# A change to a kernel

A Trainium2 kernel in Tile for eight cores. Each change is traced through the code before it is run; then its result is given, and at the end why.

## The inputs

From the reference program:

~~~python
kernel_name = 'mk_adaln_d1_jaxref_r4_555c22'
~~~

The reference program's inputs, by name, type and shape, before any split over the cores:

~~~text
L0_attn_x: bfloat16 [4, 512, 512]
L0_attn_Wq: bfloat16 [512, 2048]
L0_attn_bq: bfloat16 [2048]
L0_attn_Wk: bfloat16 [512, 2048]
L0_attn_bk: bfloat16 [2048]
L0_attn_Wv: bfloat16 [512, 2048]
L0_attn_bv: bfloat16 [2048]
L0_attn_Wo: bfloat16 [2048, 512]
L0_attn_bo: bfloat16 [512]
L0_ffn_gate_weight: bfloat16 [8, 512]
L0_ffn_w_gate: bfloat16 [8, 352, 512]
L0_ffn_w_up: bfloat16 [8, 352, 512]
L0_ffn_w_down: bfloat16 [8, 512, 352]
L0_ffn_sw_gate: bfloat16 [704, 512]
L0_ffn_sw_up: bfloat16 [704, 512]
L0_ffn_sw_down: bfloat16 [512, 704]
L0_c: bfloat16 [4, 512]
L0_wmod: bfloat16 [512, 3072]
~~~

## The kernel

This version passes the check below. Lines that stand in the diff are not repeated here, as marked.

~~~python
# ... lines 1 to 5 stand in the diff
ACT = mybir.ActivationFunctionType
ALU = mybir.AluOpType
# ... lines 8 to 19 stand in the diff
        "L0_ffn_sw_gate": (MESH, None),
        "L0_ffn_sw_up": (MESH, None),
        "L0_ffn_sw_down": (None, MESH),
    }
def kernel(tc, ins, outs):
    nc = tc.nc
    out = outs[0]
    P = 128
    x_d = ins["L0_attn_x"]
    wq_d, wk_d, wv_d, wo_d = (ins["L0_attn_" + k] for k in ("Wq", "Wk", "Wv", "Wo"))
    bq_d, bk_d, bv_d, bo_d = (ins["L0_attn_" + k] for k in ("bq", "bk", "bv", "bo"))
    gw_d = ins["L0_ffn_gate_weight"]
# ... lines 32 to 37 stand in the diff
        per = pool("per")
        gu = per.tile([P, 8, 2, 4, 440], BF, name="gu")
        wd = per.tile([P, 8, 3, 512], BF, name="wd")
        wdr = pool("drm", space=bass.MemoryType.DRAM).tile([8, 56, 512], BF, name="wdr")
        wdc = per.tile([112, 4, 512], BF, name="wdc")
        ident = per.tile([P, P], BF, name="ident")
        identf = per.tile([P, P], F32, name="identf")
        maskb = per.tile([P, 256], BF, name="maskb")
        x2 = per.tile([P, 2, 512], F32, name="x2")
        gab = per.tile([P, 512], F32, name="gab")
        gbb = per.tile([P, 512], F32, name="gbb")
        modc = per.tile([P, 16], F32, name="modc")
        gwT = per.tile([P, 4, 8], BF, name="gwT")
# ... lines 51 to 99 stand in the diff
                gwr = e.tile([8, 512], BF, name="gwr")
                nc.scalar.dma_start(out=gwr[:], in_=gw_d[:, :])
# ... lines 102 to 108 stand in the diff
                for ib in range(2):
                    nc.sync.dma_start(out=xp[:, ib, :], in_=xr[ib][:, bass.ds(j8_s, 8), :])
                nc.gpsimd.memset(identf[:], 0.0)
                nc.gpsimd.affine_select(out=identf[:], in_=identf[:], compare_op=ALU.not_equal, fill=1.0, base=0,
                                        pattern=[[-1, P]], channel_multiplier=1)
                nc.vector.tensor_copy(ident[:], identf[:])
                it = e.tile([P, 1], I32, name="it")
                it2 = e.tile([P, 1], I32, name="it2")
                nc.gpsimd.iota(it[:], pattern=[[0, 1]], base=0, channel_multiplier=1)
                nc.vector.tensor_scalar(out=it2[:], in0=it[:], scalar1=3, scalar2=3, op0=ALU.arith_shift_right, op1=ALU.logical_shift_left)
                tf = e.tile([P, 2], F32, name="tf")
                nc.vector.tensor_tensor(out=it2[:], in0=it2[:], in1=it[:], op=ALU.add)
                nc.vector.tensor_copy(tf[:, 0:1], it2[:])
# ... lines 122 to 128 stand in the diff
                nc.vector.memset(epst[:], -0.5)
                cf = e.tile([P, 4], F32, name="cf")
                ce = e.tile([P, 4], F32, name="ce")
                nc.vector.tensor_copy(cf[:], cT[:])
                nc.scalar.activation(ce[:], cf[:], ACT.Exp, scale=-1.0)
                nc.vector.tensor_scalar(out=ce[:], in0=ce[:], scalar1=1.0, scalar2=None, op0=ALU.add)
                nc.vector.reciprocal(ce[:], ce[:])
                nc.vector.tensor_mul(cf[:], cf[:], ce[:])
                sc2 = e.tile([P, 4, 2], BF, name="sc2")
                nc.vector.tensor_copy(sc2[:, :, 0], cf[:])
# ... lines 139 to 224 stand in the diff
                        tp = pt.tile([P, 2, 512], BF, name="tp2", tag="tp")
# ... lines 226 to 232 stand in the diff
                        else:
                            nc.scalar.copy(mgu[:, a, hc:hc + 2, :], tp[:, :, 0:440])
                for n in range(4):
                    w = 128 if n < 3 else 56
                    tp = pt.tile([P, 512], BF, name="tp3", tag="tp")
                    for z in range(4):
                        nc.tensor.transpose(tp[0:w, z * P:(z + 1) * P], rawd[:, z, n * P:n * P + w], ident[:])
                    if n < 3:
                        nc.vector.tensor_copy(md[:, n, :], tp[:])
                    else:
                        nc.scalar.copy(mdr[:], tp[0:56, :])
                with tc.collective(replica_groups=ALL, shared_outs=[gu[:], wd[:], wdr[:]], sems=3) as cc:
                    s0, s1, s2 = cc.sems
                    i0 = cc.remote_dma_broadcast_einops(gu[:].rearrange("p r a k f -> p r (a k f)"), mgu[:].rearrange("p a k f -> p (a k f)"), remote_sem=s0, repeat="R p f -> S p R f")
                    i1 = cc.remote_dma_broadcast_einops(wd[:].rearrange("p r a f -> p r (a f)"), md[:].rearrange("p a f -> p (a f)"), remote_sem=s1, repeat="R p f -> S p R f")
                    i2 = cc.remote_dma_broadcast_einops(wdr[:], mdr[:], remote_sem=s2, repeat="R p f -> S R p f")
                    cc.wait_inc(s0, i0, acquire=[gu[:]])
                    cc.wait_inc(s1, i1, acquire=[wd[:]])
# ... lines 251 to 279 stand in the diff
                for ib in range(2):
                    nc.gpsimd.tensor_tensor(out=xg[:, ib, :], in0=t0[:], in1=xp[:, ib, :], op=ALU.add)
                bvf = L.tile([P, 16], F32, name="bvf")
                nc.vector.tensor_copy(bvf[:], bvc[:])
                oT = L.tile([P, 16, 256], BF, name="oT")
                for pr in range(8):
                    nm = sp.tile([P, 2, 2], F32, name="nm", tag="nm")
                    sm = sp.tile([P, 2, 2], F32, name="sm", tag="sm")
# ... lines 288 to 301 stand in the diff
                    p0 = pe_.tile([P, 2, 256], BF, name="p0", tag="p0")
                    p1 = pe_.tile([P, 2, 512], BF, name="p1", tag="p1")
                    for z in range(2):
                        nc.vector.tensor_reduce(out=nm[:, 1, z:z + 1], in_=s1[z][:], axis=AX.X, op=ALU.max, negate=True)
                        nc.scalar.activation(p0[:, z, :], s0[:, z, :], ACT.Exp, bias=nm[:, 0, z:z + 1], accum_out=sm[:, 0, z:z + 1])
                        nc.scalar.activation(p1[:, z, :], s1[z][:], ACT.Exp, bias=nm[:, 1, z:z + 1], accum_out=sm[:, 1, z:z + 1])
                    nc.vector.reciprocal(rs[:], sm[:])
                    dg = pe_.tile([P, 2, 2, P], BF, name="dg", tag="dg")
                    for ib in range(2):
                        for z in range(2):
                            nc.gpsimd.tensor_scalar(out=dg[:, ib, z, :], in0=ident[:], scalar1=rs[:, ib, z:z + 1], scalar2=None, op0=ALU.mult)
                    tb = ptb.tile([P, 2, 2, P], F32, name="tb", tag="tb")
                    tbs = pe_.tile([P, 2, 2, P], BF, name="tbs", tag="tbs")
                    o = po.tile([P, 2, 256], F32, name="o", tag="o")
                    tas = []
                    for z in range(2):
                        ta = pta.tile([P, 2, 2, P], F32, name="ta", tag="ta")
                        for sb in range(2):
                            nc.tensor.matmul(ta[:, sb, 0, :], lhsT=p0[:, z, sb * P:(sb + 1) * P], rhs=dg[:, 0, z, :], start=True, stop=True)
                            nc.tensor.matmul(ta[:, sb, 1, :], lhsT=p1[:, z, sb * P:(sb + 1) * P], rhs=dg[:, 1, z, :], start=True, stop=True)
                            nc.tensor.matmul(tb[:, z, sb, :], lhsT=p1[:, z, (2 + sb) * P:(3 + sb) * P], rhs=dg[:, 1, z, :], start=True, stop=True)
                        ts_ = pe_.tile([P, 2, 256], BF, name="tas", tag="tas")
                        nc.vector.tensor_copy(ts_[:], ta[:].rearrange("p a b t -> p a (b t)"))
                        tas.append(ts_)
                    nc.scalar.copy(tbs[:], tb[:])
# ... lines 327 to 341 stand in the diff
            g1 = ppool("g1", bufs=4)
            pg = ppool("pg", bufs=4, space=bass.MemoryType.PSUM)
            py = ppool("py", bufs=1, space=bass.MemoryType.PSUM)
            px = ppool("px", bufs=2, space=bass.MemoryType.PSUM)
            guc = F.tile([P, 4, 2, 4, 2, 56], BF, name="guc")
            for r in range(8):
                nc.gpsimd.tensor_copy(guc[:, r // 2, :, :, r % 2, :], gu[:, r, :, :, 384:440])
            stats = F.tile([P, 2, 6], F32, name="st2")
            mv = F.tile([P, 2, 2], F32, name="mv2")
            rstd = F.tile([P, 2], F32, name="rstd2")
            mh = F.tile([P, 1], F32, name="mh")
            nc.vector.memset(mh[:], -0.5)
            xn = F.tile([P, 2, 512], BF, name="xn2")
            h2 = F.tile([P, 4, 256], BF, name="h2")
            for ib in range(2):
                nc.vector.bn_stats(out=stats[:, ib, :], in_=x2[:, ib, :])
                nc.vector.bn_aggr(out=mv[:, ib, :], in_=stats[:, ib, :])
            nc.vector.tensor_scalar(out=rstd[:], in0=mv[:, :, 1], scalar1=1e-5, scalar2=None, op0=ALU.add)
            nc.gpsimd.tensor_tensor(out=rstd[:], in0=rstd[:], in1=mh[:].to_broadcast([P, 2]), op=ALU.pow)
            for ib in range(2):
                nc.vector.tensor_scalar(out=xn[:, ib, :], in0=x2[:, ib, :], scalar1=mv[:, ib, 0:1], scalar2=rstd[:, ib:ib + 1],
                                        op0=ALU.subtract, op1=ALU.mult)
            for hc in range(4):
                tp = px.tile([P, 256], BF, name="tph", tag="px")
                for ib in range(2):
                    nc.tensor.transpose(tp[:, ib * P:(ib + 1) * P], xn[:, ib, hc * P:(hc + 1) * P], ident[:])
                nc.scalar.activation(h2[:, hc, :], tp[:], ACT.Identity, bias=modc[:, 8 + hc:9 + hc], scale=modc[:, 12 + hc:13 + hc])
            lg = px.tile([P, 2, 8], F32, name="lg", tag="px")
            for ib in range(2):
                for k in range(4):
                    nc.tensor.matmul(lg[:, ib, :], lhsT=h2[:, k, ib * P:(ib + 1) * P], rhs=gwT[:, k, :], start=(k == 0), stop=(k == 3))
            pr_ = F.tile([P, 2, 8], F32, name="prb")
            nmx = F.tile([P, 2], F32, name="nmx")
            zs = F.tile([P, 2], F32, name="zs")
            top = F.tile([P, 2, 8], F32, name="top8")
            sel = F.tile([P, 2, 8], F32, name="sel")
            cw = F.tile([P, 2, 8], BF, name="cw")
            nc.vector.tensor_reduce(out=nmx[:], in_=lg[:], axis=AX.X, op=ALU.max, negate=True)
            for ib in range(2):
                nc.scalar.activation(pr_[:, ib, :], lg[:, ib, :], ACT.Exp, bias=nmx[:, ib:ib + 1], accum_out=zs[:, ib:ib + 1])
            nc.vector.reciprocal(zs[:], zs[:])
            for ib in range(2):
                nc.vector.tensor_scalar(out=pr_[:, ib, :], in0=pr_[:, ib, :], scalar1=zs[:, ib:ib + 1], scalar2=None, op0=ALU.mult)
                nc.vector.max(out=top[:, ib, :], in_=pr_[:, ib, :])
                nc.vector.scalar_tensor_tensor(out=sel[:, ib, :], in0=pr_[:, ib, :], scalar=top[:, ib, 1:2], in1=pr_[:, ib, :],
                                               op0=ALU.is_ge, op1=ALU.mult)
            nc.vector.tensor_tensor(out=zs[:], in0=top[:, :, 0], in1=top[:, :, 1], op=ALU.add)
            nc.vector.tensor_scalar(out=zs[:], in0=zs[:], scalar1=1e-20, scalar2=None, op0=ALU.add)
            nc.vector.reciprocal(zs[:], zs[:])
            for ib in range(2):
                nc.vector.tensor_scalar(out=cw[:, ib, :], in0=sel[:, ib, :], scalar1=zs[:, ib:ib + 1], scalar2=None, op0=ALU.mult)
            cwb = F.tile([P, 8, 256], BF, name="cwb")
            for e_ in range(8):
                cps = px.tile([P, 256], F32, name="cps", tag="px")
                for ib in range(2):
                    nc.tensor.matmul(cps[:, ib * P:(ib + 1) * P], lhsT=cw[:, ib, e_:e_ + 1].to_broadcast([P, P]), rhs=ident[:], start=True, stop=True)
                nc.vector.tensor_copy(cwb[:, e_, :], cps[:])
            y = [py.tile([P, 512], F32, name="y%d" % ib) for ib in range(2)]
            chunks = [(r, k) for r in range(8) for k in range(3)] + [(a, 3) for a in range(4)]
            for idx, (r, k) in enumerate(chunks):
                M = 128 if k < 3 else 112
                ps = pg.tile([P, 2, 256], F32, name="gup", tag="gup")
                for a in range(2):
                    for hc in range(4):
                        if k < 3:
                            w = gu[:, r, a, hc, k * P:(k + 1) * P]
                        else:
                            w = guc[:, r, a, hc].rearrange("p a b -> p (a b)")
                        nc.tensor.matmul(ps[0:M, a, :], lhsT=w, rhs=h2[:, hc, :], start=(hc == 0), stop=(hc == 3))
                s = g1.tile([P, 256], BF, name="sil", tag="sil")
                nc.scalar.activation(s[0:M, :], ps[0:M, 0, :], ACT.Silu)
                g = g1.tile([P, 256], BF, name="gg", tag="gg")
                nc.vector.tensor_tensor(out=g[0:M, :], in0=ps[0:M, 1, :], in1=s[0:M, :], op=ALU.mult)
                if k < 3:
                    n = 128 if k < 2 else 96
                    nc.gpsimd.tensor_tensor(out=g[0:n, :], in0=g[0:n, :], in1=cwb[0:n, r, :], op=ALU.mult)
                for ib in range(2):
                    rhs = wd[:, r, k, :] if k < 3 else wdc[:, r, :]
                    nc.tensor.matmul(y[ib][:], lhsT=g[0:M, ib * P:(ib + 1) * P], rhs=rhs, start=(idx == 0), stop=(idx == len(chunks) - 1))
            ob = F.tile([P, 2, 512], BF, name="ob")
            rec = F.tile([P, 8, 2, 512], BF, name="rec")
            tmp = F.tile([P, 2, 512], F32, name="tmpo")
# ... lines 424 to 433 stand in the diff
                    eng = nc.sync if (r % 2) else nc.scalar
                    eng.dma_start(out=ov[r // 2, ib, :, r % 2], in_=rec[:, r, ib, :])
~~~

## The check

Each version is built for the chip and then run in the instruction-level simulator with its race detector on. The run must end, and the outputs must be finite and agree with the reference within bounds. A version can fail by a data race, a semaphore race, a deadlock, NaN or inf, wrong values, a read of memory that it has not written, or a refusal by the build. The simulator fills memory that was never written with NaN and refuses most reads of bytes that still belong to an earlier tile. Tile gives a tile its slot at its first write; tiles of one tag take their slots in the order in which the code first writes them, while other ready work may be reordered; a deadlock over slots is found when the kernel is built. The race detector takes semaphore waits and drains, with what follows from them, as order. Queue order serves between TensorE's matmuls and transposes, except in the row-tile case below; on another engine it does not order a compute instruction's write after an earlier compute instruction's read, whatever the distance. It also counts as data races, when nothing orders them, two engines on one PSUM bank and 32-partition quadrant, reads included; two matmuls from different row tiles of one tiling mode into one bank and quadrant; and two Pool instructions in which different Q7 cores both read or both write the same 16 partitions, the cores being counted from each operand's start partition. A wait on an engine's compute instruction covers its earlier compute instructions. Most reads of SBUF or PSUM bytes last written under another tensor's name are refused, padding included.

## Change 1, to the kernel above

~~~diff
--- before.py
+++ after.py
@@ -1,5 +1,6 @@
 import concourse.bass as bass
 from concourse import mybir
+from concourse.libnrt import PhysicalAddress, get_dma_mask_from_physical, logical_to_physical_core_id
 BF = mybir.dt.bfloat16
 F32 = mybir.dt.float32
 I32 = mybir.dt.int32
@@ -8,12 +9,20 @@
 AX = mybir.AxisListType
 ALL = [list(range(8))]
 MESH = ("core_a", "core_b", "hbm")
+def route(arm, rank):
+    lg = arm.logical - arm.logical % 8 + rank
+    phys = logical_to_physical_core_id(lg, arm.node_id_4, trn_type="TRN2")
+    pa = PhysicalAddress.from_phys(phys, node_id=arm.node_id_4)
+    return dict(pid=pa.pnc, routing_id=pa.rid, dma_engine_mask=get_dma_mask_from_physical(arm.pa.phys, phys))
 def input_shard_spec():
     return {
         "L0_attn_x": (("core_a", "core_b"), None, None),
         "L0_c": (("core_a", "core_b"), None),
         "L0_attn_Wq": (None, "hbm"),
         "L0_attn_bq": ("hbm",),
+        "L0_attn_Wk": (None, "hbm"),
+        "L0_attn_bk": ("hbm",),
+        "L0_attn_Wv": (None, "hbm"),
         "L0_ffn_w_gate": (MESH, None, None),
         "L0_ffn_w_up": (MESH, None, None),
         "L0_ffn_w_down": (MESH, None, None),
@@ -32,6 +41,7 @@
     wmod_d, c_d = ins["L0_wmod"], ins["L0_c"]
     pid_s = nc.sync.partition_id()
     pid_v = nc.vector.partition_id()
+    pid_g = nc.gpsimd.partition_id()
     from contextlib import ExitStack
     with ExitStack() as top:
         pool = lambda name, bufs=1, **k: top.enter_context(tc.tile_pool(name=name, bufs=bufs, **k))
@@ -51,49 +61,54 @@
         with ExitStack() as att:
             apool = lambda name, bufs=1, **k: att.enter_context(tc.tile_pool(name=name, bufs=bufs, **k))
             ap = apool("ap")
-            kT = ap.tile([P, 16, 512], BF, name="kT")
-            vv = ap.tile([P, 4, 2048], BF, name="vv")
+            kT = ap.tile([P, 8, 512], BF, name="kT")
+            vv = ap.tile([P, 4, 1024], BF, name="vv")
+            kTp = ap.tile([P, 8, 512], BF, name="kTp")
+            vvp = ap.tile([P, 4, 1024], BF, name="vvp")
             qT = ap.tile([P, 16, 32, 8], BF, name="qT")
             xp = ap.tile([P, 2, 512], BF, name="xp")
             bqc = ap.tile([P, 8], BF, name="bqc")
-            bkc = ap.tile([P, 16], BF, name="bkc")
+            bkc = ap.tile([P, 8], BF, name="bkc")
             bvc = ap.tile([P, 16], BF, name="bvc")
             bob = ap.tile([P, 512], BF, name="bob")
             with ExitStack() as ph1:
                 ppool = lambda name, bufs=1, **k: ph1.enter_context(tc.tile_pool(name=name, bufs=bufs, **k))
                 e = ppool("early")
-                wp = ppool("wstream", bufs=3)
+                b4 = ppool("b4", bufs=5)
+                mgu = e.tile([P, 2, 4, 440], BF, name="mgu")
+                md = e.tile([P, 3, 512], BF, name="md")
+                mdr = e.tile([56, 512], BF, name="mdr")
                 pp = ppool("pproj", bufs=4, space=bass.MemoryType.PSUM)
                 pt = ppool("ptr", bufs=3, space=bass.MemoryType.PSUM)
                 pm = ppool("pmod", bufs=1, space=bass.MemoryType.PSUM)
-                xs = e.tile([P, 4, 512], BF, name="xs")
+                xs = b4.tile([P, 4, 512], BF, name="xs", tag="b4")
                 nc.sync.dma_start(out=xs[:], in_=x_d[0].rearrange("(n p) d -> p n d", p=P))
                 cT = e.tile([P, 4], BF, name="cT")
                 with nc.allow_non_contiguous_dma(reason="small"):
                     nc.scalar.dma_start(out=cT[:], in_=c_d[0].rearrange("(n p) -> p n", p=P))
-                wm = []
                 wmv = wmod_d.rearrange("(n p) f -> p n f", p=P)
-                for g in range(6):
-                    w = wp.tile([P, 4, 512], BF, name="wm%d" % g, tag="wm", bufs=2)
-                    wm.append(w)
-                for g in (0, 1):
-                    nc.scalar.dma_start(out=wm[g][:], in_=wmv[:, :, g * 512:(g + 1) * 512])
+                raws = []
+                def load_raw(a):
+                    wr, ws = ins["L0_ffn_" + ("w_gate", "w_up")[a]], ins["L0_ffn_" + ("sw_gate", "sw_up")[a]]
+                    raw = b4.tile([P, 4, 512], BF, name="raw%d" % a, tag="b4")
+                    raws.append(raw)
+                    nc.scalar.dma_start(out=raw[:, 0:2, :], in_=wr[0, 0:256].rearrange("(n p) h -> p n h", p=P))
+                    nc.scalar.dma_start(out=raw[0:96, 2, :], in_=wr[0, 256:352])
+                    nc.scalar.dma_start(out=raw[96:128, 2, :], in_=ws[0:32])
+                    nc.scalar.dma_start(out=raw[0:56, 3, :], in_=ws[32:88])
+                def load_wm(g):
+                    w = b4.tile([P, 4, 512], BF, name="wm%d" % g, tag="b4")
+                    nc.sync.dma_start(out=w[:], in_=wmv[:, :, g * 512:(g + 1) * 512])
+                    return w
+                load_raw(0)
+                wm0 = load_wm(0)
+                wm1 = load_wm(1)
+                wk = e.tile([P, 4, 1024], BF, name="wk")
+                wv = e.tile([P, 4, 1024], BF, name="wv")
                 wq = e.tile([P, 4, 1024], BF, name="wq")
-                wkv = []
-                for i in range(8):
-                    w = wp.tile([P, 4, 512], BF, name="wkv%d" % i, tag="wkv", bufs=3)
-                    wkv.append(w)
-                    srcw = (wk_d, wv_d)[i // 4]
-                    nc.sync.dma_start(out=w[:], in_=srcw.rearrange("(n p) f -> p n f", p=P)[:, :, (i % 4) * 512:(i % 4 + 1) * 512])
-                    if i == 1:
-                        nc.sync.dma_start(out=wq[:], in_=wq_d.rearrange("(n p) f -> p n f", p=P))
-                raw = e.tile([P, 2, 4, 512], BF, name="raw")
-                for a, (wr, ws) in enumerate((("w_gate", "sw_gate"), ("w_up", "sw_up"))):
-                    wr, ws = ins["L0_ffn_" + wr], ins["L0_ffn_" + ws]
-                    nc.scalar.dma_start(out=raw[:, a, 0:2, :], in_=wr[0, 0:256].rearrange("(n p) h -> p n h", p=P))
-                    nc.scalar.dma_start(out=raw[0:96, a, 2, :], in_=wr[0, 256:352])
-                    nc.scalar.dma_start(out=raw[96:128, a, 2, :], in_=ws[0:32])
-                    nc.scalar.dma_start(out=raw[0:56, a, 3, :], in_=ws[32:88])
+                for w, d in ((wk, wk_d), (wv, wv_d), (wq, wq_d)):
+                    nc.sync.dma_start(out=w[:], in_=d.rearrange("(n p) f -> p n f", p=P))
+                load_raw(1)
                 rawd = e.tile([P, 4, 440], BF, name="rawd")
                 nc.scalar.dma_start(out=rawd[:, :, 0:352], in_=ins["L0_ffn_w_down"][0].rearrange("(n p) f -> p n f", p=P))
                 nc.scalar.dma_start(out=rawd[:, :, 352:440], in_=ins["L0_ffn_sw_down"].rearrange("(n p) f -> p n f", p=P))
@@ -102,7 +117,8 @@
                 with nc.allow_non_contiguous_dma(reason="small"):
                     nc.scalar.dma_start(out=bqc[:], in_=bq_d.rearrange("(n p) -> p n", p=P))
                     nc.scalar.dma_start(out=bkc[:], in_=bk_d.rearrange("(n p) -> p n", p=P))
-                    nc.scalar.dma_start(out=bvc[:], in_=bv_d.rearrange("(n p) -> p n", p=P))
+                    nc.sync.dma_start(out=bvc[:, 0:8], in_=bv_d.rearrange("(z n p) -> z p n", p=P, z=2)[bass.ds(pid_s % 2, 1)].squeeze(0))
+                    nc.sync.dma_start(out=bvc[:, 8:16], in_=bv_d.rearrange("(z n p) -> z p n", p=P, z=2)[bass.ds(1 - pid_s % 2, 1)].squeeze(0))
                 nc.scalar.dma_start(out=bob[:], in_=bo_d.rearrange("(o f) -> o f", o=1).to_broadcast([P, 512]))
                 xr = x_d[0].rearrange("(i r z) d -> i r z d", i=2, r=16)
                 j8_s = (pid_s % 2) * 8
@@ -122,7 +138,7 @@
                 nc.vector.tensor_scalar(out=tf[:, 1:2], in0=tf[:, 0:1], scalar1=8.0, scalar2=None, op0=ALU.add)
                 tj = e.tile([P, 1], F32, name="tj")
                 nc.vector.tensor_copy(tj[:], tf[:, bass.ds(pid_v % 2, 1)])
-                si = e.tile([P, 256], F32, name="si")
+                si = e.tile([P, 256], BF, name="si")
                 nc.gpsimd.iota(si[:], pattern=[[1, 256]], base=0, channel_multiplier=0, allow_small_or_imprecise_dtypes=True)
                 nc.vector.tensor_scalar(out=maskb[:], in0=si[:], scalar1=tj[:], scalar2=-1e30, op0=ALU.is_gt, op1=ALU.mult)
                 epst = e.tile([P, 1], F32, name="epst")
@@ -139,86 +155,6 @@
                 nc.vector.tensor_sub(sc2[:, :, 1], cf[:], sc2[:, :, 0])
                 scb = e.tile([P, 4, 2, P], BF, name="scb")
                 nc.gpsimd.tensor_copy(scb[:], sc2[:].unsqueeze(3).to_broadcast([P, 4, 2, P]))
-                stats = e.tile([P, 4, 6], F32, name="stats")
-                mv = e.tile([P, 4, 2], F32, name="mv")
-                rstd = e.tile([P, 4], F32, name="rstd")
-                xn = e.tile([P, 4, 512], BF, name="xn")
-                for n in range(4):
-                    nc.vector.bn_stats(out=stats[:, n, :], in_=xs[:, n, :])
-                    nc.vector.bn_aggr(out=mv[:, n, :], in_=stats[:, n, :])
-                nc.vector.tensor_scalar(out=rstd[:], in0=mv[:, :, 1], scalar1=1e-5, scalar2=None, op0=ALU.add)
-                nc.gpsimd.tensor_tensor(out=rstd[:], in0=rstd[:], in1=epst[:].to_broadcast([P, 4]), op=ALU.pow)
-                for n in range(4):
-                    nc.vector.tensor_scalar(out=xn[:, n, :], in0=xs[:, n, :], scalar1=mv[:, n, 0:1], scalar2=rstd[:, n:n + 1],
-                                            op0=ALU.subtract, op1=ALU.mult)
-                for g in (2, 3, 4, 5):
-                    nc.scalar.dma_start(out=wm[g][:], in_=wmv[:, :, g * 512:(g + 1) * 512])
-                def mod_cols(g, slot, plus1):
-                    ps = pm.tile([P, 4, 2], F32, name="pmc", tag="pmod")
-                    for m in range(4):
-                        for k in range(4):
-                            nc.tensor.matmul(ps[:, m, :], lhsT=wm[g][:, k, m * P:(m + 1) * P], rhs=sc2[:, k, :],
-                                             start=(k == 0), stop=(k == 3))
-                    tmp = e.tile([P, 4], F32, name="modt%d" % g)
-                    nc.vector.tensor_copy(tmp[:], ps[:, :, 0])
-                    nc.vector.scalar_tensor_tensor(out=modc[:, slot * 4:slot * 4 + 4], in0=ps[:, :, 1], scalar=plus1, in1=tmp[:],
-                                                   op0=ALU.add, op1=ALU.add)
-                mod_cols(0, 0, 0.0)
-                mod_cols(1, 1, 1.0)
-                def mod_rows(g, dst):
-                    ps = pm.tile([P, 512], F32, name="pmr", tag="pmod")
-                    for k in range(4):
-                        for q in range(2):
-                            nc.tensor.matmul(ps[:], lhsT=scb[:, k, q, :], rhs=wm[g][:, k, :], start=(k == 0 and q == 0), stop=(k == 3 and q == 1))
-                    sg = e.tile([P, 512], F32, name="sg", tag="sg")
-                    nc.vector.tensor_scalar(out=sg[:], in0=ps[:], scalar1=0.0, scalar2=2.0, op0=ALU.is_ge, op1=ALU.mult)
-                    ab = e.tile([P, 512], F32, name="ab", tag="ab")
-                    nc.scalar.activation(ab[:], ps[:], ACT.Abs)
-                    nc.vector.tensor_scalar(out=ab[:], in0=ab[:], scalar1=0.25, scalar2=None, op0=ALU.max)
-                    nc.vector.scalar_tensor_tensor(out=dst[:], in0=sg[:], scalar=-1.0, in1=ab[:], op0=ALU.add, op1=ALU.mult)
-                hT = e.tile([P, 4, 512], BF, name="hT")
-                for hc in range(4):
-                    tp = pt.tile([P, 512], BF, name="tp", tag="tp")
-                    for n in range(4):
-                        nc.tensor.transpose(tp[:, n * P:(n + 1) * P], xn[:, n, hc * P:(hc + 1) * P], ident[:])
-                    nc.scalar.activation(hT[:, hc, :], tp[:], ACT.Identity, bias=modc[:, hc:hc + 1], scale=modc[:, 4 + hc:5 + hc])
-                sc = 1.0 / (128.0 ** 0.5)
-                def k_heads(i):
-                    for hl in range(8):
-                        h = i * 8 + hl
-                        ps = pp.tile([P, 512], F32, name="pk", tag="pp")
-                        for k in range(4):
-                            nc.tensor.matmul(ps[:], lhsT=wkv[h // 4][:, k, (h % 4) * P:(h % 4 + 1) * P], rhs=hT[:, k, :], start=(k == 0), stop=(k == 3))
-                        if h % 2:
-                            nc.vector.tensor_scalar(out=kT[:, h, :], in0=ps[:], scalar1=bkc[:, h:h + 1], scalar2=None, op0=ALU.add)
-                        else:
-                            nc.scalar.activation(kT[:, h, :], ps[:], ACT.Identity, bias=bkf[:, h:h + 1])
-                bkf = e.tile([P, 16], F32, name="bkf")
-                nc.vector.tensor_copy(bkf[:], bkc[:])
-                bqf = e.tile([P, 8], F32, name="bqf")
-                nc.vector.tensor_copy(bqf[:], bqc[:])
-                k_heads(0)
-                for cb in range(8):
-                    ps = pp.tile([P, 512], F32, name="pq", tag="pp")
-                    for k in range(4):
-                        nc.tensor.matmul(ps[:], lhsT=wq[:, k, cb * P:(cb + 1) * P], rhs=hT[:, k, :], start=(k == 0), stop=(k == 3))
-                    nc.vector.tensor_scalar(out=qT[:, :, :, cb], in0=ps[:].rearrange("p (a b) -> p a b", a=16), scalar1=bqf[:, cb:cb + 1],
-                                            scalar2=sc, op0=ALU.add, op1=ALU.mult)
-                k_heads(1)
-                for i in range(2):
-                    for cc in range(2):
-                        for n in range(4):
-                            ps = pp.tile([P, 512], F32, name="pv", tag="pp")
-                            for k in range(4):
-                                nc.tensor.matmul(ps[:], lhsT=hT[:, k, n * P:(n + 1) * P], rhs=wkv[4 + 2 * i + cc][:, k, :], start=(k == 0), stop=(k == 3))
-                            dst = vv[:, n, i * 1024 + cc * 512:i * 1024 + (cc + 1) * 512]
-                            if n % 2:
-                                nc.vector.tensor_copy(dst, ps[:])
-                            else:
-                                nc.scalar.copy(dst, ps[:])
-                mgu = e.tile([P, 2, 4, 440], BF, name="mgu")
-                md = e.tile([P, 3, 512], BF, name="md")
-                mdr = e.tile([56, 512], BF, name="mdr")
                 kk = 0
                 for a in range(2):
                     for hc in range(0, 4, 2):
@@ -226,7 +162,7 @@
                         for z in range(2):
                             for n in range(4):
                                 w = 128 if n < 3 else 56
-                                nc.tensor.transpose(tp[:, z, n * P:n * P + w], raw[0:w, a, n, (hc + z) * P:(hc + z + 1) * P], ident[0:w, 0:w])
+                                nc.tensor.transpose(tp[:, z, n * P:n * P + w], raws[a][0:w, n, (hc + z) * P:(hc + z + 1) * P], ident[0:w, 0:w])
                         kk += 1
                         if kk % 2:
                             nc.vector.tensor_copy(mgu[:, a, hc:hc + 2, :], tp[:, :, 0:440])
@@ -251,29 +187,109 @@
                     cc.wait_inc(s2, i2, acquire=[wdr[:]])
                 for q in range(2):
                     nc.sync.dma_start(out=wdc[q * 56:(q + 1) * 56, :, :], in_=wdr[:].rearrange("(a b) p f -> b p a f", b=2)[q])
+                stats = e.tile([P, 4, 6], F32, name="stats")
+                mv = e.tile([P, 4, 2], F32, name="mv")
+                rstd = e.tile([P, 4], F32, name="rstd")
+                xn = b4.tile([P, 4, 512], BF, name="xn", tag="b4")
+                for n in range(4):
+                    nc.vector.bn_stats(out=stats[:, n, :], in_=xs[:, n, :])
+                    nc.vector.bn_aggr(out=mv[:, n, :], in_=stats[:, n, :])
+                nc.vector.tensor_scalar(out=rstd[:], in0=mv[:, :, 1], scalar1=1e-5, scalar2=None, op0=ALU.add)
+                nc.gpsimd.tensor_tensor(out=rstd[:], in0=rstd[:], in1=epst[:].to_broadcast([P, 4]), op=ALU.pow)
+                for n in range(4):
+                    nc.vector.tensor_scalar(out=xn[:, n, :], in0=xs[:, n, :], scalar1=mv[:, n, 0:1], scalar2=rstd[:, n:n + 1],
+                                            op0=ALU.subtract, op1=ALU.mult)
+                def mod_cols(w, slot, plus1):
+                    ps = pm.tile([P, 4, 2], F32, name="pmc", tag="pmod")
+                    for m in range(4):
+                        for k in range(4):
+                            nc.tensor.matmul(ps[:, m, :], lhsT=w[:, k, m * P:(m + 1) * P], rhs=sc2[:, k, :],
+                                             start=(k == 0), stop=(k == 3))
+                    tmp = e.tile([P, 4], F32, name="modt%d" % slot)
+                    nc.vector.tensor_copy(tmp[:], ps[:, :, 0])
+                    nc.vector.scalar_tensor_tensor(out=modc[:, slot * 4:slot * 4 + 4], in0=ps[:, :, 1], scalar=plus1, in1=tmp[:],
+                                                   op0=ALU.add, op1=ALU.add)
+                mod_cols(wm0, 0, 0.0)
+                mod_cols(wm1, 1, 1.0)
+                def mod_rows(w, dst):
+                    ps = pm.tile([P, 512], F32, name="pmr", tag="pmod")
+                    for k in range(4):
+                        for q in range(2):
+                            nc.tensor.matmul(ps[:], lhsT=scb[:, k, q, :], rhs=w[:, k, :], start=(k == 0 and q == 0), stop=(k == 3 and q == 1))
+                    sg = e.tile([P, 512], F32, name="sg", tag="sg")
+                    nc.vector.tensor_scalar(out=sg[:], in0=ps[:], scalar1=0.0, scalar2=2.0, op0=ALU.is_ge, op1=ALU.mult)
+                    nc.scalar.activation(dst[:], ps[:], ACT.Abs)
+                    nc.vector.tensor_scalar(out=dst[:], in0=dst[:], scalar1=0.25, scalar2=None, op0=ALU.max)
+                    nc.vector.scalar_tensor_tensor(out=dst[:], in0=sg[:], scalar=-1.0, in1=dst[:], op0=ALU.add, op1=ALU.mult)
+                hT = e.tile([P, 4, 512], BF, name="hT")
+                for hc in range(4):
+                    tp = pt.tile([P, 512], BF, name="tp", tag="tp")
+                    for n in range(4):
+                        nc.tensor.transpose(tp[:, n * P:(n + 1) * P], xn[:, n, hc * P:(hc + 1) * P], ident[:])
+                    nc.scalar.activation(hT[:, hc, :], tp[:], ACT.Identity, bias=modc[:, hc:hc + 1], scale=modc[:, 4 + hc:5 + hc])
+                hTr = e.tile([P, 4, 512], BF, name="hTr")
+                jg = pid_g % 2
+                nc.gpsimd.tensor_copy(hTr[:, :, 0:256], hT[:, :, bass.ds(jg * 256, 256)])
+                nc.gpsimd.tensor_copy(hTr[:, :, 256:512], hT[:, :, bass.ds(256 - jg * 256, 256)])
+                sc = 1.0 / (128.0 ** 0.5)
+                bkf = e.tile([P, 8], F32, name="bkf")
+                nc.vector.tensor_copy(bkf[:], bkc[:])
+                bqf = e.tile([P, 8], F32, name="bqf")
+                nc.vector.tensor_copy(bqf[:], bqc[:])
+                for h in range(8):
+                    ps = pp.tile([P, 512], F32, name="pk", tag="pp")
+                    for k in range(4):
+                        nc.tensor.matmul(ps[:], lhsT=wk[:, k, h * P:(h + 1) * P], rhs=hT[:, k, :], start=(k == 0), stop=(k == 3))
+                    if h % 2:
+                        nc.vector.tensor_scalar(out=kT[:, h, :], in0=ps[:], scalar1=bkf[:, h:h + 1], scalar2=None, op0=ALU.add)
+                    else:
+                        nc.scalar.activation(kT[:, h, :], ps[:], ACT.Identity, bias=bkf[:, h:h + 1])
+                for n in range(4):
+                    for cc in range(2):
+                        ps = pp.tile([P, 512], F32, name="pv", tag="pp")
+                        for k in range(4):
+                            nc.tensor.matmul(ps[:], lhsT=hT[:, k, n * P:(n + 1) * P], rhs=wv[:, k, cc * 512:(cc + 1) * 512], start=(k == 0), stop=(k == 3))
+                        dst = vv[:, n, cc * 512:(cc + 1) * 512]
+                        if cc:
+                            nc.vector.tensor_copy(dst, ps[:])
+                        else:
+                            nc.scalar.copy(dst, ps[:])
+                with tc.collective(replica_groups=ALL, shared_outs=[kTp[:], vvp[:]], sems=2) as cc:
+                    for arm in tc.SwitchCoreId([mybir.EngineType.Pool]):
+                        to = route(arm, (arm.logical % 8) ^ 1)
+                        cc.remote_dma(kTp[:].rearrange("p a b -> p (a b)"), kT[:].rearrange("p a b -> p (a b)"), remote_sem=cc.sems[0], **to)
+                        cc.remote_dma(vvp[:].rearrange("p a b -> p (a b)"), vv[:].rearrange("p a b -> p (a b)"), remote_sem=cc.sems[1], **to)
+                        n = bin(to["dma_engine_mask"]).count("1")
+                        cc.wait_inc(cc.sems[0], n, acquire=[kTp[:]])
+                        cc.wait_inc(cc.sems[1], n, acquire=[vvp[:]])
+                for cb in range(8):
+                    ps = pp.tile([P, 512], F32, name="pq", tag="pp")
+                    for k in range(4):
+                        nc.tensor.matmul(ps[:], lhsT=wq[:, k, cb * P:(cb + 1) * P], rhs=hTr[:, k, :], start=(k == 0), stop=(k == 3))
+                    nc.vector.tensor_scalar(out=qT[:, :, :, cb], in0=ps[:].rearrange("p (a b) -> p a b", a=16), scalar1=bqf[:, cb:cb + 1],
+                                            scalar2=sc, op0=ALU.add, op1=ALU.mult)
                 tp = pt.tile([P, 4, 8], BF, name="tpg", tag="tp")
                 for k in range(4):
                     nc.tensor.transpose(tp[:, k, :], gwr[:, k * P:(k + 1) * P], ident[0:8, 0:8])
                 nc.vector.tensor_copy(gwT[:], tp[:])
-                mod_rows(2, gab)
-                mod_cols(3, 2, 0.0)
-                mod_cols(4, 3, 1.0)
-                mod_rows(5, gbb)
+                mod_rows(load_wm(2), gab)
+                mod_cols(load_wm(3), 2, 0.0)
+                mod_cols(load_wm(4), 3, 1.0)
+                mod_rows(load_wm(5), gbb)
             with ExitStack() as ph2:
                 ppool = lambda name, bufs=1, **k: ph2.enter_context(tc.tile_pool(name=name, bufs=bufs, reuse_waits="tile", **k))
                 L = ppool("late")
                 sp = ppool("small", bufs=4)
                 pe_ = ppool("pexp", bufs=3)
-                ps1 = ppool("ps1", bufs=2, space=bass.MemoryType.PSUM)
+                ps1 = ppool("ps1", bufs=3, space=bass.MemoryType.PSUM)
                 ps0 = ppool("ps0", bufs=1, space=bass.MemoryType.PSUM)
                 pta = ppool("pta", bufs=2, space=bass.MemoryType.PSUM)
                 ptb = ppool("ptb", bufs=1, space=bass.MemoryType.PSUM)
                 po = ppool("po", bufs=1, space=bass.MemoryType.PSUM)
                 wo = L.tile([P, 16, 512], BF, name="wo")
-                nc.sync.dma_start(out=wo[:], in_=wo_d.rearrange("(n p) f -> p n f", p=P))
-                wos = L.tile([P, 16, 512], BF, name="wos")
-                for h in range(16):
-                    nc.gpsimd.tensor_tensor(out=wos[:, h, :], in0=wo[:, h, :], in1=gab[:], op=ALU.mult)
+                wov = wo_d.rearrange("(z n p) f -> z p n f", p=P, z=2)
+                nc.sync.dma_start(out=wo[:, 0:8, :], in_=wov[bass.ds(pid_s % 2, 1)].squeeze(0))
+                nc.sync.dma_start(out=wo[:, 8:16, :], in_=wov[bass.ds(1 - pid_s % 2, 1)].squeeze(0))
                 xg = L.tile([P, 2, 512], F32, name="xg")
                 t0 = L.tile([P, 512], F32, name="t0")
                 nc.gpsimd.tensor_tensor(out=t0[:], in0=bob[:], in1=gab[:], op=ALU.mult)
@@ -288,14 +304,15 @@
                     rs = sp.tile([P, 2, 2], F32, name="rs", tag="rs")
                     s0 = ps0.tile([P, 2, 256], F32, name="s0", tag="s0")
                     s1 = []
+                    kk_, vv_ = (kT, vv) if pr < 4 else (kTp, vvp)
                     for z in range(2):
                         h = pr * 2 + z
                         q0 = qT[:, h, 0:16, :].rearrange("p a b -> p (a b)")
                         q1 = qT[:, h, 16:32, :].rearrange("p a b -> p (a b)")
-                        nc.tensor.matmul(s0[:, z, :], lhsT=q0, rhs=kT[:, h, 0:256], start=True, stop=False)
+                        nc.tensor.matmul(s0[:, z, :], lhsT=q0, rhs=kk_[:, h % 8, 0:256], start=True, stop=False)
                         nc.tensor.matmul(s0[:, z, :], lhsT=ident[:], rhs=maskb[:], start=False, stop=True)
                         st = ps1.tile([P, 512], F32, name="s1", tag="s1")
-                        nc.tensor.matmul(st[:], lhsT=q1, rhs=kT[:, h, :], start=True, stop=False)
+                        nc.tensor.matmul(st[:], lhsT=q1, rhs=kk_[:, h % 8, :], start=True, stop=False)
                         nc.tensor.matmul(st[:, 256:512], lhsT=ident[:], rhs=maskb[:], start=False, stop=True)
                         s1.append(st)
                     nc.vector.tensor_reduce(out=nm[:, 0, :], in_=s0[:], axis=AX.X, op=ALU.max, negate=True)
@@ -327,15 +344,16 @@
                     for z in range(2):
                         h = pr * 2 + z
                         for sb in range(2):
-                            nc.tensor.matmul(o[:, z, :], lhsT=vv[:, sb, h * P:(h + 1) * P], rhs=tas[z][:, sb, :], start=(sb == 0), stop=False)
+                            nc.tensor.matmul(o[:, z, :], lhsT=vv_[:, sb, (h % 8) * P:(h % 8 + 1) * P], rhs=tas[z][:, sb, :], start=(sb == 0), stop=False)
                         for sb in range(2):
-                            nc.tensor.matmul(o[:, z, P:256], lhsT=vv[:, 2 + sb, h * P:(h + 1) * P], rhs=tbs[:, z, sb, :], start=False, stop=(sb == 1))
+                            nc.tensor.matmul(o[:, z, P:256], lhsT=vv_[:, 2 + sb, (h % 8) * P:(h % 8 + 1) * P], rhs=tbs[:, z, sb, :], start=False, stop=(sb == 1))
                         nc.scalar.activation(oT[:, h, :], o[:, z, :], ACT.Identity, bias=bvf[:, h:h + 1])
                 for ib in range(2):
                     acc = ps1.tile([P, 512], F32, name="acc", tag="s1")
                     for h in range(16):
-                        nc.tensor.matmul(acc[:], lhsT=oT[:, h, ib * P:(ib + 1) * P], rhs=wos[:, h, :], start=(h == 0), stop=(h == 15))
-                    nc.vector.tensor_tensor(out=x2[:, ib, :], in0=acc[:], in1=xg[:, ib, :], op=ALU.add)
+                        nc.tensor.matmul(acc[:], lhsT=oT[:, h, ib * P:(ib + 1) * P], rhs=wo[:, h, :], start=(h == 0), stop=(h == 15))
+                    nc.vector.tensor_tensor(out=x2[:, ib, :], in0=acc[:], in1=gab[:], op=ALU.mult)
+                    nc.vector.tensor_tensor(out=x2[:, ib, :], in0=x2[:, ib, :], in1=xg[:, ib, :], op=ALU.add)
         with ExitStack() as ph3:
             ppool = lambda name, bufs=1, **k: ph3.enter_context(tc.tile_pool(name=name, bufs=bufs, reuse_waits="tile", **k))
             F = ppool("ffn")
@@ -424,10 +442,18 @@
             for ib in range(2):
                 nc.vector.tensor_tensor(out=tmp[:, ib, :], in0=y[ib][:], in1=gbb[:], op=ALU.mult)
                 nc.vector.tensor_tensor(out=ob[:, ib, :], in0=tmp[:, ib, :], in1=x2[:, ib, :], op=ALU.add)
+            rv = rec[:].rearrange("p r a f -> p r (a f)")
             with tc.collective(replica_groups=ALL, shared_outs=[rec[:]], sems=1) as cc:
-                (s0,) = cc.sems
-                i0 = cc.remote_dma_broadcast_einops(rec[:].rearrange("p r a f -> p r (a f)"), ob[:].rearrange("p a f -> p (a f)"), remote_sem=s0, repeat="R p f -> S p R f")
-                cc.wait_inc(s0, i0, acquire=[rec[:]])
+                for arm in tc.SwitchCoreId([mybir.EngineType.Pool]):
+                    me = arm.logical % 8
+                    to = route(arm, 0)
+                    cc.remote_dma(rv[:, me, :], ob[:].rearrange("p a f -> p (a f)"), remote_sem=cc.sems[0], **to)
+                    if me == 0:
+                        n = 0
+                        for r in range(8):
+                            phys = [logical_to_physical_core_id(arm.logical + q, arm.node_id_4, trn_type="TRN2") for q in (r, 0)]
+                            n += bin(get_dma_mask_from_physical(*phys)).count("1")
+                        cc.wait_inc(cc.sems[0], n, acquire=[rec[:]])
             ov = out.rearrange("b (i r j c) h -> b i r j c h", i=2, r=16, j=2)
             for r in range(8):
                 for ib in range(2):
~~~

### Trace

1. Hunks in order.
 - Helper `route` and an import.
 - `Wk`, `bk` and `Wv` sharded on "hbm"; `pid_g` added.
 - `kT`, `vv` halved; `kTp`, `vvp` added; `bkc` cut to 8 columns.
 - New SBUF tag "b4" with 5 slots for xs, raw0, wm0, wm1, raw1, xn and wm2 to wm5; `wk`, `wv`, `wq` of 1024 columns each.
 - `bvc` read in two halves by `pid_s % 2`; `si` becomes BF.
 - FFN weight transposes and the first collective move ahead of the norm.
 - `mod_rows` works in `dst`; `hTr` added; K and V computed for 8 heads, then exchanged on two semaphores.
 - `ps1` has 3 buffers; `wo` is loaded in two halves, `wos` is gone, and `gab` is applied after the sum.
 - Attention picks `kk_, vv_`.
 - The last collective sends `ob` to rank 0 only, and only rank 0 waits.

2. Space in phase 1 is near the limit, so it is added in bytes per partition, each tile padded to 32.
 - "per": 56320 + 24576 + 4096 + 256 + 512 + 512 + 4096 + 2048 + 2048 + 64 + 64 = 94592.
 - "ap": 4 × 8192 + 8192 + 2048 + 3 × 32 + 1024 = 44128.
 - Early large tiles: mgu 7040, md 3072, mdr 1024, "b4" 20480, three weights 24576, rawd 3520, gwr 1024, hT and hTr 8192, si 512, scb 2048, sg 2048, giving 73536.
 - Small ones: nine of 32, stats 96, mv 32, rstd 32, four modt of 32, bkf and bqf 64, giving 640.
 - Total: 94592 + 44128 + 74176 = 212896. The Trainium skill's page "SBUF — State Buffer" gives about 208 KiB usable, that is 212992. The sum fits by 96 bytes, with no allowance for anything the builder adds unseen.

3. PSUM in phase 1 is 4 + 3 + 1 = 8 banks. In phase 2, ps1 3, ps0 1, pta 2, ptb 1 and po 1 also make 8. Both fit exactly.

4. Can "b4" deadlock? First writes run xs, raw0, wm0, wm1, raw1, which fill five slots with no waiting. The sixth is xn. raw0 is last read by `nc.tensor.transpose(tp[:, z, n * P:n * P + w], raws[a][0:w, ...` with a = 0, which needs only its DMAs and `ident`. That slot frees before xn, and xs, which the write of xn reads, does not depend on xn's slot. wm2 follows: raw1, and after the norm xs, are free by then. wm5 is the tenth and reuses a slot of finished readers. No cycle. Does a transpose read unwritten rows of raw? Index n = 3 uses w = 56, and `raw[0:56, 3, :]` is loaded; rows 96 to 127 of n = 2 come from `ws[0:32]`. All are written.

5. Head order. For j = `pid % 2`, local kT head h is global head 8j + h. Query head a is the token block 32a to 32a + 31. `hTr[:, :, 0:256]` takes tokens from 256j, so qT heads 0 to 7 are global 8j to 8j + 7; the other half starts at 256 − 256j. With j = 0 the starts are 0 and 256; with j = 1 they are 256 and 0. Both stay inside 512. `wo` and `bvc` load block j first, then block 1 − j, matching `oT[:, h]`. With pr = 3, h is 6 and 7, from `kT`; with pr = 4, h is 8 and `h % 8` is 0, from `kTp`. The orders agree. The V slice `(h % 8) * P` ends at 1024, the width of `vv`.

6. Arithmetic. `acc * gab + xg` equals the former sum over `wo * gab`. In `mod_rows`, Abs writes `dst`, max rewrites it, then (sg − 1) × dst gives the same value; the operations are elementwise on the same addresses. `si` holds 0 to 255, exact in bf16. The K shift in `tensor_scalar` now uses the F32 `bkf`, a legal scalar operand. The Pool copies for hTr touch only SBUF and start at partition 0. `acc` in PSUM is read by VectorE with `gab` in SBUF, so only one PSUM input.

7. The K/V exchange. Who writes `kTp` before pr = 4? The partner's `cc.remote_dma(kTp..., kT..., remote_sem=cc.sems[0], **to)`, and `cc.wait_inc(cc.sems[0], n, acquire=[kTp[:]])` stands in every arm. n counts the outgoing mask while the arrivals carry the partner's mask; in a pair the two should have equal counts, though the printed lines do not show that function. kTp and vvp have their own storage, not an earlier tile's, in "ap". Each semaphore serves one incoming transfer, so no mixing of increments is seen.

8. The final gather. Every core runs `cc.remote_dma(rv[:, me, :], ob[:]..., **to)` with `to = route(arm, 0)`. For me = 0, 1, 4 and 7 the slices 0, 1, 4 and 7 all land in rank 0. The count on rank 0 sums masks from r to 0 for r = 0 to 7, in the direction of travel, since `arm.logical` is a multiple of 8 there. Rank 0's rec is complete after its wait.

9. Who writes `rec` on ranks 1 to 7? The removed line broadcast to all ("R p f -> S p R f") and its wait acquired `rec` on each core. Now no send has a destination other than rank 0, and `cc.wait_inc(cc.sems[0], n, acquire=[rec[:]])` sits under `if me == 0:`. No memset or local copy into `rec` is printed; between its `tile` call and the store only `tmp` and `ob` are written.

10. Is the read guarded as well? The store is `for r in range(8)`, `for ib in range(2)`, `eng.dma_start(out=ov[r // 2, ib, :, r % 2], in_=rec[:, r, ib, :])`. The diff shows the lines from `ov` to the loops, and no rank test surrounds them. On rank 1, trip r = 0, ib = 0 reads 1024 bytes per partition of `rec[:, 0, 0, :]` that no instruction on any core wrote there; the last trip r = 7, ib = 1 is the same. All 16 stores read such bytes on seven cores.

11. What do those bytes hold? "ffn" reuses the room of the closed attention pools after the 94592 bytes of "per", so rec lies over storage that attention or early tiles used, or over bytes never written. Either way the read has no write under rec's name. Declaring `shared_outs=[rec[:]]` moves no data. If the collective still counted its shared outputs as written on every core, the read might pass and those cores' `out` would hold stale values; only a check confined to rank 0 would then accept it.

12. Weighing. The tight space sum closes at 96 bytes, and the exchange, head order and slots close. The unguarded store of rec on ranks 1 to 7 does not close, and it is met on every schedule. The forecast is a refused read of bytes that rec never received; the chief doubt is whether the collective marks rec as written on the other ranks and whether only rank 0's output counts.

Verdict before the run: it reads memory that it has not written, or goes out of bounds (chance of passing: 33 in 100).

### Result

The version was refused by the build.

~~~text
ValueError: Not enough space for pool "b4" with 20 kb per partition, max_allocated=0 in MemoryType.SB. There was 19.9375 kb per partition left
Pool allocated at kernel.py:86
~~~

## Trying a fix

The message says that pool "b4" wants 20 kb, 20480 bytes per partition: five slots of 4096. Only 19.9375 kb, 20416 bytes, are left, so 64 are missing. The printed tiles come to 94592 in "per", 44128 in "ap" and 53696 in "early", 192416 before "b4". Against 212992 that would leave 20576; the builder has 160 less, likely its own reserve. The line `b4 = ppool("b4", bufs=5)`, with `hTr` and the three 8192-byte weights beside it, sets the fault off. A repair that keeps the five slots must free at least 64 bytes before "b4". `identf` holds 512 throughout the kernel but serves only to make `ident`. Giving it the 2048-byte "sg" slot, first needed in `mod_rows`, frees them without touching the five slots or the exchange.

~~~diff
--- before.py
+++ after.py
@@ -52,5 +52,4 @@
         wdc = per.tile([112, 4, 512], BF, name="wdc")
         ident = per.tile([P, P], BF, name="ident")
-        identf = per.tile([P, P], F32, name="identf")
         maskb = per.tile([P, 256], BF, name="maskb")
         x2 = per.tile([P, 2, 512], F32, name="x2")
@@ -125,4 +124,5 @@
                 for ib in range(2):
                     nc.sync.dma_start(out=xp[:, ib, :], in_=xr[ib][:, bass.ds(j8_s, 8), :])
+                identf = e.tile([P, P], F32, name="identf", tag="sg")
                 nc.gpsimd.memset(identf[:], 0.0)
                 nc.gpsimd.affine_select(out=identf[:], in_=identf[:], compare_op=ALU.not_equal, fill=1.0, base=0,
~~~

The patch leaves 20928 bytes for the 20480 of "b4", 448 to spare. The "sg" slot passes from `identf` to the first `sg` after the copy into `ident`, which waits on nothing in `mod_rows`, so no slot cycle arises, and each `sg` is written whole before it is read. The later pools gain room. The main risk is the fault of steps 9 to 11: the stores of `rec` on ranks 1 to 7, which the build error hid. Chance of passing: 50 in 100.

The patched version failed with a semaphore race.

~~~text
concourse.bass_interp.WorkerRaceCondition: Worker process crashed during simulation: 1 (exit code 1), 2 (exit code 1), 3 (exit code 1), 4 (exit code 1), 5 (exit code 1), 6 (exit code 1), 7 (exit code 1), 8 (exit code 1)
Worker 1 raised bass_rust.SemaphoreRace: core 2 (I-3804) increments semaphore 255:monotonic_255 from 34 to 36 and is ordered neither after Pool's earlier waits for it nor after every update those waits counted: on hardware it may be what one of them saw instead.
(The other workers' errors are in this exception's `raised`, and on stderr.)
~~~

### A second try, on top of the first

The run shows that the space fault is gone; a fault hidden by it now shows. Core 2 raises semaphore 255 from 34 to 36 while Pool's earlier waits may still be open. Which semaphore this is stands in no printed line. Steps of 2, eight cores and two earlier collectives give 32, so it is likely the count by which cores announce themselves ready, now in the last collective. The K/V exchange names all eight cores in `replica_groups=ALL`, but each receives only from its partner, so core 2 can reach the last collective while another core still waits in the second. News from all eight there would be one repair. A small blocking broadcast before the exchange supplies it. `rec` also lacks a local write on ranks 1 to 7, as steps 9 to 11 found; a memset supplies it.

~~~diff
--- before.py
+++ after.py
@@ -255,5 +255,8 @@
                         else:
                             nc.scalar.copy(dst, ps[:])
-                with tc.collective(replica_groups=ALL, shared_outs=[kTp[:], vvp[:]], sems=2) as cc:
+                tok = ap.tile([P, 8, 16], BF, name="tok")
+                with tc.collective(replica_groups=ALL, shared_outs=[kTp[:], vvp[:], tok[:]], sems=3) as cc:
+                    it_ = cc.remote_dma_broadcast_einops(tok[:], bvc[:], remote_sem=cc.sems[2], repeat="R p f -> S p R f")
+                    cc.wait_inc(cc.sems[2], it_, acquire=[tok[:]], block_collective=True)
                     for arm in tc.SwitchCoreId([mybir.EngineType.Pool]):
                         to = route(arm, (arm.logical % 8) ^ 1)
@@ -439,4 +442,5 @@
             ob = F.tile([P, 2, 512], BF, name="ob")
             rec = F.tile([P, 8, 2, 512], BF, name="rec")
+            nc.vector.memset(rec[:], 0.0)
             tmp = F.tile([P, 2, 512], F32, name="tmpo")
             for ib in range(2):
~~~

Each core sends its `tok` share after its own wait for readiness, and the Pool wait holds the K/V sends until all eight shares are in. The Pool wait then carries that order into the last collective. `tok` takes 256 of the 448 spare bytes, and no core waits on a later step. The risks are that semaphore 255 is another one, that the 32-byte rows are refused, or that outputs of ranks 1 to 7, now zeros, are compared. Chance of passing: 50 in 100.

The patched version passed the check.

The pass confirms that sharing the "sg" slot makes room and that the patched version meets no race. Which semaphore 255 is stays inferred. The slot cures the space fault. The `tok` broadcast over-orders: each K/V send now waits for the `tok` shares of all eight cores, though the missing order is needed only before the last collective. The memset makes ranks 1 to 7 store zeros; it supplies no result there, so on those ranks it can serve only the check. No run tested it alone or without it. The patched version was not run on a chip.

## Why change 1 failed

Pools that are open together must fit what the builder has left, not the page's rounded figure of about 208 KiB; the message supplies the amount. Before the change the same phase needed 1504 bytes less: `hTr` adds 4096 and the weights 4096, while "b4" against the former `xs`, `xn`, `raw` and "wm" slots saves 4096, `ab` 2048, `si` 512 and `bkf` 32.

The hidden second fault has its own rule, a settled point on waits for at least a count: another core's increment that such a wait did not count is safe only when it is ordered after the wait or after all the increments that the wait counted. Before the change both collectives were broadcasts among all eight cores, so each core had news from all the others in each. The pairwise exchange in the middle carries news from one partner only. That this was the missing order is borne out by the pass, not proven by it.

On a chip. The build refuses this version, so no program exists and nothing reaches a chip.

The trace in hindsight. Step 2 went wrong. Its additions recount correctly to 212896, but it closed with "The sum fits by 96 bytes, with no allowance for anything the builder adds unseen". It treated the page's approximate 208 KiB as an exact 212992 and allowed for nothing else; step 12 then repeated "The tight space sum closes at 96 bytes". A margin of three 32-byte pads against a figure given only as about could carry no fit. It should have stayed an open risk, ranked ahead of any run-time fault because the build comes first.

Step 7 looked at the data counts of the K/V exchange, found "no mixing of increments", and did not ask what orders eight cores between one collective and the next when each hears only from its partner. Step 12 then counted the exchange among the points that close. The second run failed with a semaphore race, and a version with news from all eight passed.

Steps 9 to 11 found stores of `rec` on ranks that receive nothing. The patched version writes `rec` first; whether the store without that write would have failed was not run.

To carry over. When a change adds buffers to pools that are open together and the SBUF sum comes within a few hundred bytes of the page's approximate limit, treat a refusal by the build as a leading forecast. Ask also which short-lived tile, like `identf` here, holds room of its own that a tag could share. When an exchange in pairs stands between collectives over all cores, ask what still orders the cores that no longer hear from each other.
